# A change to a kernel

A Trainium2 kernel in raw Bass. Each change is traced through the code before it is run; then its result is given, and at the end why.

## The kernel

This version passes the check below. Parts that the changes do not touch are left out, as marked.

~~~python
import numpy as np
import concourse.bass as bass
from concourse import mybir
from contextlib import ExitStack
F32 = mybir.dt.float32
I32 = mybir.dt.int32
U32 = mybir.dt.uint32
ALU = mybir.AluOpType
ACT = mybir.ActivationFunctionType
AX = mybir.AxisListType
N = 64
P = 128
D = 128
STEPS = N - 2
HALF = N // 2
POINTS = (16, 28, 28)
MOST = max(POINTS)
PASSES = len(POINTS)
# ... lines 19 to 30 left out
C_GRID = C_PAIR + P
C_PT = C_GRID + POINTS[0]
C_DOWN = C_PT + MOST
C_J = C_DOWN + N
C_THR = C_J + 1
C_COLS = C_THR + N
def constants():
# ... lines 38 to 44 left out
    c[:, C_GRID:C_GRID + POINTS[0]] = (i[:, None] % N) * POINTS[0] + np.arange(1, POINTS[0] + 1)
    c[:, C_PT:C_PT + MOST] = np.arange(1, MOST + 1)
# ... lines 47 to 49 left out
    return c
class Count:
    def __init__(self, eng, sem):
        self.eng, self.sem, self.n = eng, sem, 0
    def inc(self, ins):
        self.n += 1
        ins.then_inc(self.sem, 1)
        return self.n
    def chain(self, ins):
        self.eng.wait_ge(self.sem, self.inc(ins))
        return self.n
class Events:
    MADE = dict(
        vector=["deg_ready", "dinv_diag", "lap_ready", "lap_sym", "lap_half_out", "lap_flipped", "tri_parts", "qb_low",
                "l1_scale", "lam_ready", "pivots_ready", "znorm2", "z_ready", "zt_ready", "x_ready0"]
        + [f"{n}{r + (n == 'x_ready')}" for r in range(REFINE) for n in ("ax_ready", "gdiag_ready", "sdiag_ready", "e_ready", "x_ready")]
        + ["ut_ready", "u_ready"],
        tensor=["dinv_rows", "lap_turned", "lap_half", "lap_whole", "tri_rows", "qb_gram", "pivots_moved", "z_turned", "u_first"]
        + [f"{n}{r}" for r in range(REFINE) for n in ("ax_made", "gram_ready", "s_ready", "grow_ready", "srow_ready", "x_next", "xt_next")]
        + ["w_ready", "blocks_ready", "turned_blocks_ready"],
        scalar=["deg_root", "l1_mean", "qt_ready", "l1_var", "l1_root", "znorm", "ut_blocks"],
    )
    def __init__(self, S):
        self.sem = {name: S(f"eig_{engine}_event") for engine, names in self.MADE.items() for name in names}
        self.place = {name: i + 1 for names in self.MADE.values() for i, name in enumerate(names)}
    def on(self, name):
        return self.sem[name], 1
    def at(self, name):
        return self.sem[name], self.place[name]
def eig_memory(sb, wide):
    m = {}
    for name, shape in dict(
        A=[N, N], AT=[P, N], rowsum=[P, 4], dinv=[P, 4], dd=[P, N], L=[N, N], H=[N, N],
        Ah=[P, N], QT=[N, N], Q=[N, N], c=[N, 8], AI=[N, 2 * N],
        T=[N, N], QA=[N, N], B=[N, N], VR=[N, N], VRT=[N, N], hjunk=[N, N], SS=[N, N], VV=[N, N], YY=[N, N], F=[N, N],
        PA=[N, N], PAT=[N, N], PB=[N, N], PBT=[N, N], WA=[N, N], WB=[N, N], YTN=[N, N],
        TB=[P, N], EB=[P, N], NE2=[P, N], lim=[P, 8], xs=[P, MOST], RC=[P, MOST], cnt=[P, MOST], below=[N, P],
        JX=[P, MOST], SG=[P, 4 * MOST],
# ... lines 88 to 94 stand in the diff
    size = HALF * MOST
# ... lines 96 to 101 stand in the diff
    trailing = N - 1 - k
    return trailing, trailing - 1
def tridiagonal_vector(nc, dve, S, E, C, m, ps):
    V, c, SS = nc.vector, m["c"], m["SS"]
    hd, hp, ha = S("hh_dve"), S("hh_pe"), S("hh_act")
    A = m["AI"][:, N:2 * N]
    unit = C[0:N, C_ID:C_ID + N]
    alpha, square, row = ps[0][0:N, 0:1], ps[0][0:N, 1:2], ps[5]
    sign, size, guarded, beta, inverse, root = (c[:, i:i + 1] for i in (0, 1, 2, 3, 6, 7))
    for k in range(STEPS):
        t, j = at_step(k)
        G, v, y = SS[:, k:k + 1], m["VV"][0:t, k:k + 1], m["YY"][0:t, k:k + 1]
        def done(n):
            dve.wait_ge(hd, k * ND + n)
        dve.wait_ge(hp, k * NP + 1)
        V.tensor_scalar(sign, alpha, 0.0, 2.0, ALU.is_ge, ALU.mult).then_inc(hd, 1)
        V.tensor_scalar(guarded, square, 1e-36, None, ALU.max).then_inc(hd, 1)
        done(1)
        V.scalar_tensor_tensor(out=size, in0=sign, scalar=-1.0, in1=alpha, op0=ALU.add, op1=ALU.mult).then_inc(hd, 1)
        done(3)
        dve.wait_ge(ha, k * NA + 1)
        V.scalar_tensor_tensor(out=beta, in0=root, scalar=size, in1=guarded, op0=ALU.mult, op1=ALU.add).then_inc(hd, 1)
        V.scalar_tensor_tensor(out=G, in0=sign, scalar=-1.0, in1=root, op0=ALU.add, op1=ALU.mult).then_inc(hd, 1)
        done(4)
        V.reciprocal(inverse, beta).then_inc(hd, 1)
        done(5)
        V.scalar_tensor_tensor(out=v, in0=unit[0:t, j:j + 1], scalar=SS[0:t, k:k + 1], in1=A[0:t, t:t + 1], op0=ALU.mult,
                               op1=ALU.add).then_inc(hd, 1)
        dve.wait_ge(hp, k * NP + 4)
        dve.wait_ge(ha, k * NA + 2)
        V.scalar_tensor_tensor(out=m["T"][0:t, 0:t], in0=row[0:t, 0:t], scalar=SS[0:t, k:k + 1],
                               in1=m["QA"][0:t, 0:t], op0=ALU.mult, op1=ALU.add).then_inc(hd, 1)
        done(7)
        V.tensor_tensor(y, v, inverse[0:t, :], ALU.mult).then_inc(hd, 1)
        done(9)
        V.scalar_tensor_tensor(out=m["B"][0:t, 0:t], in0=m["T"][0:t, 0:t], scalar=y,
                               in1=A[0:t, 0:t], op0=ALU.mult, op1=ALU.subtract).then_inc(hd, 1)
        done(10)
        dve.wait_ge(ha, k * NA + 4)
        V.scalar_tensor_tensor(out=m["hjunk"][0:t, 0:t], in0=m["B"][0:t, 0:t], scalar=1.0, in1=m["VR"][0:t, 0:t],
                               op0=ALU.mult, op1=ALU.mult, accum_out=c[0:t, 5:6]).then_inc(hd, 1)
# ... lines 143 to 145 left out
        V.scalar_tensor_tensor(out=A[0:t, 0:t], in0=m["VRT"][0:t, 0:t], scalar=c[0:t, 5:6], in1=m["B"][0:t, 0:t],
                               op0=ALU.mult, op1=ALU.subtract).then_inc(hd, 1)
        done(12)
def tridiagonal_tensor(nc, pe, S, E, C, m, ps):
# ... lines 150 to 152 left out
    unit = C[0:N, C_ID:C_ID + N]
    for k in range(STEPS):
        t, j = at_step(k)
        def from_column(out, rows, col, rhs):
            T.matmul(out, A[0:rows, col:col + 1].to_broadcast([rows, N]), rhs, start=True, stop=True).then_inc(hp, 1)
# ... lines 158 to 167 left out
def tridiagonal_scalar(nc, act, S, E, C, m, ps, t):
# ... lines 169 to 192 left out
def basis_tensor(nc, pe, S, E, C, m, ps):
    T = nc.tensor
    ident, flip = C[0:N, C_ID:C_ID + N], C[0:N, C_FLIP:C_FLIP + N]
    pe.wait_ge(S("hh_dve"), STEPS * ND)
    T.matmul(ps[7][0:N, 0:N], m["VV"], m["YY"], start=True, stop=True).then_inc(*E.on("qb_gram"))
    T.matmul(ps[5][0:N, 0:N], m["VV"], flip, start=True, stop=True)
    T.matmul(ps[5][0:N, N:2 * N], m["YY"], flip, start=True, stop=True).then_inc(S("qb_turned"), 1)
    pe.wait_ge(*E.at("qb_low"))
    T.transpose(ps[6][0:N, 0:N], m["PAT"], ident).then_inc(S("qb_turned"), 1)
    a, at, b, bt, w, x = m["PA"], m["PAT"], m["PB"], m["PBT"], m["WA"], m["WB"]
    for i in range(LEVELS):
        pe.wait_ge(S("qb_got"), 3 * i + 3)
        T.matmul(ps[5][0:N, 0:N], ident, w, start=True, stop=False)
        T.matmul(ps[5][0:N, 0:N], a, w, start=False, stop=True).then_inc(S("qb_level"), 1)
        if i + 1 < LEVELS:
            T.matmul(ps[6][0:N, 0:N], at, a, start=True, stop=True)
            T.matmul(ps[6][0:N, N:2 * N], a, at, start=True, stop=True).then_inc(S("qb_level"), 1)
        a, at, b, bt, w, x = b, bt, a, at, x, w
    pe.wait_ge(S("qb_got"), 3 * LEVELS + 1)
    T.matmul(ps[5][0:N, 0:N], ident, ident, start=True, stop=False)
    T.matmul(ps[5][0:N, 0:N], m["YTN"], w, start=False, stop=True).then_inc(S("qb_level"), 1)
def basis_scalar(nc, act, S, E, m, ps):
    F, got, level = nc.scalar, S("qb_got"), S("qb_level")
    act.wait_ge(S("qb_turned"), 1)
    F.copy(m["WA"], ps[5][0:N, 0:N]).then_inc(got, 1)
    F.activation(m["YTN"], ps[5][0:N, N:2 * N], ACT.Copy, scale=-1.0).then_inc(got, 1)
    act.wait_ge(S("qb_turned"), 2)
    F.copy(m["PA"], ps[6][0:N, 0:N]).then_inc(got, 1)
    into = [(m["PB"], m["PBT"], m["WB"]), (m["PA"], m["PAT"], m["WA"])]
    for i in range(LEVELS):
        p, pt, w = into[i % 2]
        act.wait_ge(level, 2 * i + 1)
        F.copy(w, ps[5][0:N, 0:N]).then_inc(got, 1)
        if i + 1 < LEVELS:
            act.wait_ge(level, 2 * i + 2)
            F.copy(p, ps[6][0:N, 0:N]).then_inc(got, 1)
            F.copy(pt, ps[6][0:N, N:2 * N]).then_inc(got, 1)
    act.wait_ge(level, 2 * LEVELS)
# ... lines 231 to 237 stand in the diff
    sect = S("sect_dve")
    for p, points in enumerate(POINTS):
        done = [sect_at(p)]
        TX, PV = m["TX"][p], m["PV"][p]
        xs, RC, JX, cnt = (m[n][:, 0:points] for n in ("xs", "RC", "JX", "cnt"))
        def link(ins):
            done[0] += 1
            ins.then_inc(sect, 1)
            dve.wait_ge(sect, done[0])
        places = C[:, C_PT:C_PT + points] if p else C[:, C_GRID:C_GRID + points]
        link(V.tensor_scalar(xs, places, lim[:, 4:5], lim[:, 3:4], ALU.mult, ALU.add))
        if p:
            dve.wait_ge(S("sect_sign"), p * HALF)
        link(V.tensor_tensor(TX, TB[:, 0:HALF].unsqueeze(2).to_broadcast([P, HALF, points]),
                             xs.unsqueeze(1).to_broadcast([P, HALF, points]), ALU.subtract))
        last = TX[:, 0, :]
        halves = (slice(0, points // 2), slice(points // 2, points))
        def step(ins):
            done[0] += 1
            ins.then_inc(sect, 1)
        for i in range(1, HALF):
            for h in halves:
                if i > 1:
                    dve.wait_ge(sect, done[0] - 1)
                step(V.reciprocal(RC[:, h], last[:, h]))
            for h in halves:
                dve.wait_ge(sect, done[0] - 1)
                step(V.scalar_tensor_tensor(out=PV[:, i, h], in0=RC[:, h], scalar=NE2[:, i - 1:i], in1=TX[:, i, h],
                                            op0=ALU.mult, op1=ALU.add))
            last = PV[:, i, :]
            if p == 1 and i == SCALE_AT:
                first_norm_scale(nc, dve, rest, S, E, t)
        dve.wait_ge(sect, done[0])
        link(V.reciprocal(RC[0:N, :], last[0:N, :]))
        link(V.tensor_scalar(JX[0:N, :], RC[0:N, :], NE2[0:N, HALF - 1:HALF], None, ALU.mult))
        link(V.tensor_copy(JX[N:P, :], last[N:P, :]))
        dve.wait_ge(S("sect_join"), p + 1)
        link(V.tensor_scalar(RC, ps[2][:, 0:points], 0.0, 2.0, ALU.is_ge, ALU.mult))
        dve.wait_ge(S("sect_added"), (p + 1) * HALF)
        link(V.tensor_tensor(cnt, RC, ps[0][:, 0:points], ALU.add))
        if p == 0:
            link(V.tensor_tensor(m["CMP"], cnt[0:N, :].unsqueeze(1).to_broadcast([N, N, points]),
                                 C[0:N, C_THR:C_THR + N].unsqueeze(2).to_broadcast([N, N, points]), ALU.is_ge))
            link(V.tensor_reduce(m["below"][:, 0:N], m["CMP"], AX.X, ALU.add))
            link(V.tensor_copy(m["below"][:, N:P], m["below"][:, 0:N]))
            dve.wait_ge(S("sect_grid"), 1)
            link(V.scalar_tensor_tensor(out=lim[:, 3:4], in0=ps[3][:, 0:1], scalar=lim[:, 4:5], in1=lim[:, 3:4],
# ... lines 285 to 294 stand in the diff
    applied = 0
    for p, points in enumerate(POINTS):
        for i in range(HALF):
            n = p * HALF + i
            act.wait_ge(S("sect_dve"), sect_at(p) + 2 + 4 * i)
            if n >= 4:
                act.wait_ge(S("sect_added"), n - 3)
            pivot = m["PV"][p][:, i, :] if i else m["TX"][p][:, 0, :]
            nc.scalar.activation(SG[:, n % 4, 0:points], pivot, ACT.Sign).then_inc(S("sect_sign"), 1)
            if p == 0 and i >= HALF - LATE_SUMS:
                first_norm_sum(nc, act, S, E, t, EARLY_SUMS + i - (HALF - LATE_SUMS))
            elif p * HALF + i > HALF + SCALE_AT + 2 and applied < N:
                first_norm_apply(nc, act, S, E, t, applied)
                applied += 1
        if p == 0:
            first_norm_root(nc, act, S, E, t)
    for q in range(applied, N):
        first_norm_apply(nc, act, S, E, t, q)
def sections_tensor(nc, pe, S, E, C, m, ps):
    T = nc.tensor
    pair = C[:, C_PAIR:C_PAIR + P]
    SG = m["SG"].rearrange("p (w q) -> p w q", w=4)
    for p, points in enumerate(POINTS):
        if p:
            pe.wait_ge(S("sect_dve"), sect_at(p))
        for i in range(HALF):
            n = p * HALF + i
            rows = P if i + 1 < HALF else N
            pe.wait_ge(S("sect_sign"), n + 1)
            T.matmul(ps[0][:, 0:points], pair[0:rows, :], SG[0:rows, n % 4, 0:points], start=(i == 0),
                     stop=(i == HALF - 1)).then_inc(S("sect_added"), 1)
        pe.wait_ge(S("sect_dve"), sect_at(p) + CHAIN + 3)
        T.matmul(ps[2][:, 0:points], pair, m["JX"][:, 0:points], start=True, stop=True).then_inc(S("sect_join"), 1)
        if p == 0:
            pe.wait_ge(S("sect_dve"), sect_at(p) + CHAIN + 8)
            T.matmul(ps[3][:, 0:1], m["below"], C[0:N, C_ONE:C_ONE + 1], start=True,
                     stop=True).then_inc(S("sect_grid"), 1)
def eig_vector(nc, dve, S, E, C, m, ps, t, rest):
    UB, UTB, AHB = t["UB"], t["UTB"], t["AHB"]
    V = nc.vector
    own = Count(dve, S("eig_dve"))
    ch = own.chain
    ident = C[0:N, C_ID:C_ID + N]
# ... lines 338 to 341 left out
    own.inc(V.tensor_reduce(rs[0:N, 0:1], A[:, :], AX.X, ALU.add))
    own.inc(V.tensor_reduce(rs[0:N, 1:2], AT[0:N, :], AX.X, ALU.add))
    ch(V.tensor_tensor(m["sq"][:, :], A[:, :], ident, ALU.mult))
    ch(V.tensor_reduce(rs[0:N, 2:3], m["sq"][:, :], AX.X, ALU.add))
# ... lines 346 to 371 left out
    ch(V.tensor_tensor(m["Ah"][N:P, :], AT[N:P, :], C[N:P, C_ID + N:C_ID + P], ALU.add))
# ... lines 373 to 375 left out
    ch(V.memset(AHB[:, :], 0.0))
    for h in (0, N):
        ch(V.tensor_tensor(AHB[h:h + N, h:h + N], m["Ah"][h:h + N, :], ps[0][h:h + N, N:2 * N], ALU.mult))
    ch(V.tensor_copy(m["AI"][:, 0:N], ident))
    dve.wait_ge(*E.at("lap_whole"))
    V.tensor_copy(m["AI"][:, N:2 * N], ps[1][0:N, 0:N]).then_inc(*E.on("lap_flipped"))
    dve.wait_ge(*E.at("lap_flipped"))
    tridiagonal_vector(nc, dve, S, E, C, m, ps)
    SS, AI, F = m["SS"], m["AI"], m["F"]
    dve.wait_ge(S("hh_dve"), STEPS * ND)
    V.tensor_tensor(m["sq"][:, :], AI[:, N:2 * N], ident, ALU.mult).then_inc(*E.on("tri_parts"))
    dve.wait_ge(*E.at("qb_gram"))
    V.scalar_tensor_tensor(out=m["PAT"], in0=ps[7][0:N, 0:N], scalar=-1.0, in1=C[0:N, C_LOW:C_LOW + N], op0=ALU.mult,
                           op1=ALU.mult).then_inc(*E.on("qb_low"))
    TB, EB, NE2, lim = m["TB"], m["EB"], m["NE2"], m["lim"]
    own.inc(V.memset(UB[:, :], 0.0))
    own.inc(V.memset(UTB[:, :], 0.0))
    ch(V.memset(EB[:, :], 0.0))
    ch(V.tensor_scalar(F[:, 0:STEPS], SS[:, 0:STEPS], 0.0, None, ALU.not_equal))
    ch(V.scalar_tensor_tensor(out=F[:, 0:STEPS], in0=ps[4][0:N, 0:STEPS], scalar=0.0, in1=F[:, 0:STEPS],
                              op0=ALU.is_equal, op1=ALU.mult))
    ch(V.tensor_scalar(F[:, 0:STEPS], F[:, 0:STEPS], -2.0, 1.0, ALU.mult, ALU.add))
    dve.wait_ge(*E.at("tri_rows"))
    tri = ps[1]
    own.inc(V.tensor_copy(TB[0:N, :], tri[0:N, 0:N][:, ::-1]))
    own.inc(V.tensor_copy(TB[N:P, :], tri[N:P, 0:N]))
    own.inc(V.tensor_scalar(EB[0:N, 0:STEPS], tri[0:N, N:N + STEPS], -1.0, None, ALU.mult))
    own.inc(V.tensor_copy(EB[0:N, STEPS:STEPS + 1], tri[0:N, N + STEPS:N + STEPS + 1]))
    own.inc(V.tensor_scalar(EB[N:P, 1:STEPS + 1], tri[N:P, N:N + STEPS][:, ::-1], -1.0, None, ALU.mult))
    ch(V.tensor_copy(EB[N:P, 0:1], tri[N:P, N + STEPS:N + STEPS + 1]))
    ch(V.tensor_tensor(NE2[:, :], EB[:, :], EB[:, :], ALU.mult))
    own.inc(V.tensor_scalar(m["NEB"], EB[0:N, :], -1.0, None, ALU.mult))
    ch(V.tensor_scalar(NE2[:, :], NE2[:, :], 1e-30, -1.0, ALU.max, ALU.mult))
    ch(V.tensor_reduce(lim[:, 0:1], TB[:, :], AX.X, ALU.max, apply_absolute_value=True))
    ch(V.tensor_reduce(lim[:, 1:2], EB[:, :], AX.X, ALU.max, apply_absolute_value=True))
    ch(V.scalar_tensor_tensor(out=lim[:, 2:3], in0=lim[:, 1:2], scalar=2.0, in1=lim[:, 0:1],
                              op0=ALU.mult, op1=ALU.add))
    ch(V.tensor_scalar(lim[:, 2:3], lim[:, 2:3], 1.001, 1e-20, ALU.mult, ALU.add))
# ... lines 414 to 425 stand in the diff
    V.tensor_scalar(m["PVC"][:, :], PV, BIG, -BIG, ALU.min, ALU.max).then_inc(*E.on("pivots_ready"))
    dve.wait_ge(*E.at("pivots_ready"))
    DF, DM, NEB = m["PVC"][0:N, :], m["DM"], m["NEB"]
    g, g2, oh, rf, rb = m["g"], m["g2"], m["onehot"], m["rf"], m["rb"]
    a = own.inc(V.reciprocal(rf[:, :], DF))
    b = own.inc(V.tensor_tensor(g[:, :], DF, TX[0:N, :], ALU.subtract))
    own.inc(V.memset(rb[:, 0:1], 0.0))
    dve.wait_ge(own.sem, a)
    a = own.inc(V.tensor_scalar(rf[:, :], rf[:, :], 1e18, -1e18, ALU.min, ALU.max))
    dve.wait_ge(*E.at("pivots_moved"))
    ch(V.tensor_copy(DM[:, :], ps[3][0:N, 0:N][:, ::-1]))
    own.inc(V.tensor_tensor(rf[:, 0:N], rf[:, 0:N], NEB[0:N, 0:N], ALU.mult))
    b = own.inc(V.tensor_tensor(g[:, :], g[:, :], DM[:, :], ALU.add))
    a = own.inc(V.reciprocal(rb[:, 1:N], DM[:, 1:N]))
    dve.wait_ge(own.sem, b)
    b = own.inc(V.tensor_tensor(g[:, :], g[:, :], g[:, :], ALU.mult))
    dve.wait_ge(own.sem, a)
    a = own.inc(V.tensor_scalar(rb[:, 1:N], rb[:, 1:N], 1e18, -1e18, ALU.min, ALU.max))
    dve.wait_ge(own.sem, b)
    b = own.inc(V.tensor_reduce(m["zc"][:, 0:1], g[:, :], AX.X, ALU.min))
    dve.wait_ge(own.sem, a)
    own.inc(V.tensor_tensor(rb[:, 1:N], rb[:, 1:N], NEB[0:N, 0:N - 1], ALU.mult))
    dve.wait_ge(own.sem, b)
    ch(V.scalar_tensor_tensor(out=g2[:, :], in0=g[:, :], scalar=m["zc"][:, 0:1], in1=C[0:N, C_DOWN:C_DOWN + N],
                              op0=ALU.is_le, op1=ALU.mult))
    ch(V.tensor_reduce(m["zc"][:, 1:2], g2[:, :], AX.X, ALU.max))
    ch(V.tensor_scalar(oh[:, :], g2[:, :], m["zc"][:, 1:2], None, ALU.is_equal))
    a = own.inc(V.tensor_tensor_scan(m["zf"][:, :], rb[:, :], oh[:, :], 0.0, ALU.mult, ALU.add))
    b = own.inc(V.tensor_tensor_scan(m["zb"][:, :][:, ::-1], rf[:, :][:, ::-1], oh[:, :][:, ::-1], 0.0, ALU.mult, ALU.add))
    Z = m["Z"]
    dve.wait_ge(own.sem, a)
    ch(V.tensor_tensor(m["zf"][:, :], m["zf"][:, :], oh[:, :], ALU.subtract))
    ch(V.tensor_tensor(Z[:, :], m["zf"][:, :], m["zb"][:, :], ALU.add))
    ch(V.tensor_scalar(Z[:, :], Z[:, :], 1e15, -1e15, ALU.min, ALU.max))
    V.scalar_tensor_tensor(out=m["sq"][:, :], in0=Z[:, :], scalar=1.0, in1=Z[:, :], op0=ALU.mult, op1=ALU.mult,
                           accum_out=m["zc"][:, 2:3]).then_inc(*E.on("znorm2"))
    dve.wait_ge(*E.at("znorm"))
    ch(V.reciprocal(m["zc"][:, 4:5], m["zc"][:, 3:4]))
    V.tensor_scalar(Z[:, :], Z[:, :], m["zc"][:, 4:5], None, ALU.mult).then_inc(*E.on("z_ready"))
    W, sc, sg = m["W"], m["sc"], m["sg"]
    cuts, after = slice(15, 48, 16), slice(16, 49, 16)
# ... lines 467 to 472 left out
    V.tensor_copy(m["X"][:, :], ps[5][0:N, 0:N]).then_inc(*E.on("x_ready0"))
    own.inc(V.tensor_copy(m["XT"][:, :], ps[6][0:N, N:2 * N]))
    own.inc(V.tensor_copy(m["Q"][:, :], ps[6][0:N, 0:N]))
    R, LD, num, den, zc = m["R"], m["LD"], m["num"], m["den"], m["zc"]
    mask = m["mask"].bitcast(U32)
    grow, srow = ps[7][0:N, 0:N], ps[5][0:N, 0:N]
    for r in range(REFINE):
        dve.wait_ge(*E.at(f"ax_made{r}"))
        V.tensor_copy(m["AX"][:, :], ps[1][0:N, 0:N]).then_inc(*E.on(f"ax_ready{r}"))
        dve.wait_ge(*E.at(f"gram_ready{r}"))
        V.scalar_tensor_tensor(out=m["sq"][:, :], in0=ident, scalar=1.0, in1=ps[0][0:N, 0:N], op0=ALU.mult, op1=ALU.mult,
                               accum_out=zc[:, 5:6]).then_inc(*E.on(f"gdiag_ready{r}"))
        a = own.inc(V.tensor_tensor(R[:, :], ident, ps[0][0:N, 0:N], ALU.subtract))
        dve.wait_ge(*E.at(f"gdiag_ready{r}"))
        b = own.inc(V.reciprocal(zc[:, 5:6], zc[:, 5:6]))
        dve.wait_ge(own.sem, a)
        own.inc(V.scalar_tensor_tensor(out=LD[:, :], in0=R[:, :], scalar=0.5, in1=ident, op0=ALU.mult, op1=ALU.add))
        dve.wait_ge(*E.at(f"s_ready{r}"))
        V.scalar_tensor_tensor(out=m["sq2"][:, :], in0=ident, scalar=1.0, in1=ps[2][0:N, 0:N], op0=ALU.mult, op1=ALU.mult,
                               accum_out=zc[:, 6:7]).then_inc(*E.on(f"sdiag_ready{r}"))
# ... lines 493 to 495 left out
        ch(V.tensor_copy(m["GR"][:, :], grow))
        ch(V.tensor_tensor(m["AX"][:, :], ps[2][0:N, 0:N], m["GR"][:, :], ALU.mult))
        ch(V.tensor_tensor(m["AX"][:, :], m["AX"][:, :], ident, ALU.add))
        dve.wait_ge(*E.at(f"srow_ready{r}"))
        a = own.inc(V.scalar_tensor_tensor(out=den[:, :], in0=m["GR"][:, :], scalar=zc[:, 7:8], in1=srow, op0=ALU.mult,
                                           op1=ALU.subtract))
        b = own.inc(V.scalar_tensor_tensor(out=num[:, :], in0=R[:, :], scalar=-1.0, in1=srow, op0=ALU.mult, op1=ALU.mult))
        dve.wait_ge(own.sem, a)
        a = own.inc(V.tensor_tensor(m["den2"][:, :], den[:, :], den[:, :], ALU.mult))
        dve.wait_ge(own.sem, b)
        b = own.inc(V.tensor_tensor(num[:, :], num[:, :], m["AX"][:, :], ALU.subtract))
        dve.wait_ge(own.sem, a)
        a = own.inc(V.tensor_scalar(m["inv"][:, :], m["den2"][:, :], 1.0 / BIG ** 2, None, ALU.add))
        dve.wait_ge(own.sem, b)
        b = own.inc(V.tensor_tensor(den[:, :], num[:, :], den[:, :], ALU.mult))
        dve.wait_ge(own.sem, a)
        a = own.inc(V.reciprocal(m["inv"][:, :], m["inv"][:, :]))
        c = own.inc(V.tensor_tensor(num[:, :], num[:, :], num[:, :], ALU.mult))
        dve.wait_ge(own.sem, a)
        own.inc(V.tensor_tensor(m["E0"][:, :], den[:, :], m["inv"][:, :], ALU.mult))
        dve.wait_ge(own.sem, c)
        ch(V.scalar_tensor_tensor(out=mask, in0=num[:, :], scalar=4.0, in1=m["den2"][:, :], op0=ALU.mult, op1=ALU.is_le))
        V.copy_predicated(LD[:, :], mask, m["E0"][:, :]).then_inc(*E.on(f"e_ready{r}"))
        dve.wait_ge(*E.at(f"x_next{r}"))
        V.tensor_copy(m["X"][:, :], ps[4][0:N, 0:N]).then_inc(*E.on(f"x_ready{r + 1}"))
        dve.wait_ge(*E.at(f"xt_next{r}"))
        own.inc(V.tensor_copy(m["XT"][:, :], ps[6][0:N, 0:N]))
# ... lines 523 to 526 left out
        if r == 1:
            ch(V.tensor_tensor(sc[:, 4:5], m["lim"][0:N, 0:1], m["lim"][0:N, 1:2], ALU.max))
            ch(V.tensor_scalar(sc[:, 4:5], sc[:, 4:5], 7e-7 / 2 ** 0.5, None, ALU.mult))
            ch(V.tensor_tensor(sc[:, 4:5], sc[:, 4:5], sc[:, 4:5], ALU.mult))
    heavy, tied, sign = m["picks"][:, 0:1], m["picks"][:, 1:2], sc[:, 8:9]
# ... lines 532 to 536 left out
    b = own.inc(V.scalar_tensor_tensor(out=m["sq"][:, 0:N // 2], in0=W[:, 0:N // 2], scalar=1.0, in1=W[:, 0:N // 2],
                                       op0=ALU.mult, op1=ALU.mult, accum_out=sc[:, 6:7]))
    dve.wait_ge(own.sem, a)
    a = own.inc(V.tensor_tensor(sc[:, 3:4], sc[:, 1:2], EB[0:N, 31:32], ALU.mult))
    own.inc(V.tensor_copy(sign, sc[:, 2:3]))
    dve.wait_ge(own.sem, b)
    b = own.inc(V.tensor_scalar(heavy, sc[:, 6:7], 0.5, None, ALU.is_gt))
    dve.wait_ge(own.sem, a)
    a = own.inc(V.scalar_tensor_tensor(out=tied, in0=sc[:, 3:4], scalar=sc[:, 3:4], in1=sc[:, 4:5], op0=ALU.mult,
                                       op1=ALU.is_gt))
    dve.wait_ge(own.sem, b)
    ch(V.copy_predicated(sign, heavy, sc[:, 0:1]))
    ch(V.copy_predicated(sign, tied, sc[:, 1:2]))
    ch(V.tensor_scalar(sc[:, 9:10], sign, 0.0, 2.0, ALU.is_lt, ALU.mult))
    twin = m["XT"].unsqueeze(1).to_broadcast([N, 2, N])
    V.scalar_tensor_tensor(out=m["UT2"].rearrange("p (h n) -> p h n", h=2), in0=twin, scalar=sc[:, 9:10], in1=twin,
                           op0=ALU.mult, op1=ALU.subtract).then_inc(*E.on("ut_ready"))
# ... lines 554 to 556 left out
def eig_tensor(nc, pe, S, E, C, m, ps):
    T = nc.tensor
    ident, ones, flip = C[0:N, C_ID:C_ID + N], C[0:N, C_ONE:C_ONE + P], C[0:N, C_FLIP:C_FLIP + N]
    twice = C[0:N, C_PAIR:C_PAIR + P]
# ... lines 561 to 567 left out
    pe.wait_ge(*E.at("lap_ready"))
    T.transpose(ps[1][0:N, 0:N], m["H"][:, :], ident).then_inc(*E.on("lap_turned"))
    pe.wait_ge(*E.at("lap_sym"))
    mm(ps[2][0:N, 0:N], m["L"][:, :], flip).then_inc(*E.on("lap_half"))
    pe.wait_ge(*E.at("lap_half_out"))
    mm(ps[1][0:N, 0:N], m["H"][:, :], flip).then_inc(*E.on("lap_whole"))
    tridiagonal_tensor(nc, pe, S, E, C, m, ps)
    pe.wait_ge(*E.at("tri_parts"))
    mm(ps[1][:, 0:N], ones, m["sq"])
    mm(ps[1][:, N:N + STEPS], twice, m["SS"][:, 0:STEPS])
    mm(ps[1][:, N + STEPS:N + STEPS + 1], m["AI"][0:1, N + 1:N + 2].to_broadcast([1, P]), ones[0:1, 0:1]
       ).then_inc(*E.on("tri_rows"))
    basis_tensor(nc, pe, S, E, C, m, ps)
    sections_tensor(nc, pe, S, E, C, m, ps)
    pe.wait_ge(*E.at("pivots_ready"))
    mm(ps[3][0:N, 0:N], C[:, C_ID + N:C_ID + P], m["PVC"][:, :]).then_inc(*E.on("pivots_moved"))
    pe.wait_ge(*E.at("qt_ready"))
    T.transpose(ps[6][0:N, 0:N], m["QT"][:, :], ident)
    pe.wait_ge(*E.at("z_ready"))
    T.transpose(ps[4][0:N, 0:N], m["Z"][:, :], ident).then_inc(*E.on("z_turned"))
    pe.wait_ge(*E.at("zt_ready"))
    mm(ps[6][0:N, N:2 * N], m["ZT"][:, :], m["QT"][:, :])
    mm(ps[5][0:N, 0:N], m["QT"][:, :], m["ZT"][:, :]).then_inc(*E.on("u_first"))
    for r in range(REFINE):
        pe.wait_ge(*E.at(f"x_ready{r}"))
        mm(ps[1][0:N, 0:N], m["L"][:, :], m["X"][:, :]).then_inc(*E.on(f"ax_made{r}"))
        mm(ps[0][0:N, 0:N], m["X"][:, :], m["X"][:, :]).then_inc(*E.on(f"gram_ready{r}"))
        pe.wait_ge(*E.at(f"ax_ready{r}"))
        mm(ps[2][0:N, 0:N], m["X"][:, :], m["AX"][:, :]).then_inc(*E.on(f"s_ready{r}"))
        pe.wait_ge(*E.at(f"gdiag_ready{r}"))
        mm(ps[7][0:N, 0:N], ones[:, 0:N], m["sq"][:, :]).then_inc(*E.on(f"grow_ready{r}"))
        pe.wait_ge(*E.at(f"sdiag_ready{r}"))
        mm(ps[5][0:N, 0:N], ones[:, 0:N], m["sq2"][:, :]).then_inc(*E.on(f"srow_ready{r}"))
        pe.wait_ge(*E.at(f"e_ready{r}"))
        mm(ps[4][0:N, 0:N], m["XT"][:, :], m["LD"][:, :]).then_inc(*E.on(f"x_next{r}"))
        mm(ps[6][0:N, 0:N], m["LD"][:, :], m["XT"][:, :]).then_inc(*E.on(f"xt_next{r}"))
    pe.wait_ge(*E.at(f"x_ready{REFINE}"))
    mm(ps[0][0:N, 0:N], m["X"][:, :], m["Q"][:, :]).then_inc(*E.on("w_ready"))
# ... lines 606 to 611 stand in the diff
    act.wait_ge(S("eig_dve"), 1)
    nc.scalar.activation(m["c"][:, 2:4], m["c"][:, 0:2], ACT.Sqrt).then_inc(*E.on("deg_root"))
    tridiagonal_scalar(nc, act, S, E, C, m, ps, t)
    basis_scalar(nc, act, S, E, m, ps)
    sections_scalar(nc, act, S, E, m, t)
    act.wait_ge(*E.at("znorm2"))
    nc.scalar.activation(m["zc"][:, 3:4], m["zc"][:, 2:3], ACT.Sqrt).then_inc(*E.on("znorm"))
    act.wait_ge(*E.at("turned_blocks_ready"))
    nc.scalar.copy(t["UTB"][0:N, 0:N], ps[2][0:N, 0:N]).then_inc(S("ut_half"), 1)
    nc.scalar.copy(t["UTB"][N:P, N:P], ps[2][N:P, 0:N]).then_inc(*E.on("ut_blocks"))
TILES = 16
PAIRS = 4
TOK = PAIRS * P
E8 = 8
HID0 = 341
CH0 = [(0, 128), (128, 128), (256, 85)]
CH1 = 4
EPS = 1e-5
GQ = 8
GROUPS = N // GQ
GT = GQ // PAIRS
TS = 256
TOKENS = TILES * TOK
NT = (2 * TOKENS + E8 * (TS - 1)) // TS
CAP = TOKENS + TS
ROW = P + 2
NOWHERE = 1 << 20
WB = (2 * HID0 + 3 * P, 2 * CH1 * P + CH1)
WST = (WB[0], WB[1] + P)
WSH = 2 * CH1 * P + CH1 + P
CHUNKS = (3, CH1)
BLOCKS = 10
SPLIT = (True, True)
PURE = -(-(TOKENS - E8 * (TS - 1)) // TS)
FIRSTS = (TOKENS + E8 * (TS - 1)) // TS
EARLY = 54
RING = 18
# ... lines 649 to 689 left out
def per_q(ap):
    return ap.unsqueeze(2).to_broadcast([P, GQ, E8])
# ... lines 692 to 697 left out
class Router:
    def __init__(self, nc, S, K, t, ps, layer):
        self.nc, self.S, self.K, self.t, self.layer = nc, S, K, t, layer
# ... lines 701 to 717 left out
    def choose(self, dve, own, g):
        V, r, s = self.nc.vector, self.t["rt"], self.s
# ... lines 720 to 726 left out
        own.chain(V.tensor_reduce(c["m1"], group(lg), AX.X, ALU.max))
        own.chain(V.tensor_tensor(group(r["a"]), group(lg), per_q(c["m1"]), ALU.is_equal))
# ... lines 729 to 731 left out
        own.chain(V.tensor_reduce(c["mx"], group(r["b"]), AX.X, ALU.max))
        own.chain(V.tensor_tensor(group(r["o1"]), group(r["b"]), per_q(c["mx"]), ALU.is_equal))
        own.chain(V.scalar_tensor_tensor(out=r["a"], in0=r["o1"], scalar=-1e30, in1=lg, op0=ALU.mult, op1=ALU.add))
        own.chain(V.tensor_reduce(c["m2"], group(r["a"]), AX.X, ALU.max))
        V.tensor_tensor(c["d"], c["m2"], c["m1"], ALU.subtract).then_inc(s("gap"), 1)
        own.chain(V.tensor_tensor(group(r["b"]), group(r["a"]), per_q(c["m2"]), ALU.is_equal))
        own.chain(V.tensor_tensor(r["b"], r["b"], w8, ALU.mult))
        own.chain(V.tensor_reduce(c["mx"], group(r["b"]), AX.X, ALU.max))
        own.chain(V.tensor_tensor(group(r["o2"]), group(r["b"]), per_q(c["mx"]), ALU.is_equal))
# ... lines 741 to 746 left out
        V.tensor_tensor(by_expert(e), by_expert(e), self.t["carry"][:, g, :].unsqueeze(2).to_broadcast(
# ... lines 748 to 769 left out
    def place(self, dve, own, g):
        V, r, s, c = self.nc.vector, self.t["rt"], self.s, self.t["rc"]
# ... lines 772 to 777 left out
        dve.wait_ge(own.sem, n1)
        with self.nc.allow_low_precision(reason="whole numbers below 2**24"):
            V.tensor_reduce(self.t["slot"][:, 0, qs], group(r["a"]), AX.X, ALU.add).then_inc(s("slots"), 1)
            dve.wait_ge(own.sem, n2)
            V.tensor_reduce(second[:, qs], group(r["b"]), AX.X, ALU.add).then_inc(s("slots"), 1)
    def gates(self, dve, own, g):
        V, r, s, c = self.nc.vector, self.t["rt"], self.s, self.t["rc"]
        qs = slice(g * GQ, (g + 1) * GQ)
        dve.wait_ge(s("exp"), self.past("exp", (g + 1) * (2 - self.layer)))
        if self.layer == 0:
            own.chain(V.tensor_reduce(c["m1"], group(r["x"]), AX.X, ALU.add))
# ... lines 789 to 794 left out
        V.tensor_copy(self.t["pay"][:, qs, P + 1], c["m1"]).then_inc(own.sem, 1); own.n += 1
        own.chain(V.tensor_tensor(self.t["gate2"][:, qs], c["m1"], c["e2"], ALU.mult))
        V.nop().then_inc(s("gates"), 1)
    def scatter(self, pool, g, xs, ready):
# ... lines 799 to 801 left out
        for q in range(g * GQ, (g + 1) * GQ):
            self.send(q, 0, xs).then_inc(self.s("sent"), 16)
# ... lines 804 to 809 left out
    def send(self, q, k, xs):
        return self.nc.gpsimd.indirect_dma_start(
            out=xs, out_offset=bass.IndirectOffsetOnAxis(ap=self.t["slot"][:, k, q:q + 1], axis=0),
            in_=self.t["pay"][:, q, :], in_offset=None, bounds_check=E8 * CAP - 1, oob_is_err=False)
    def all_sent(self, eng):
        eng.wait_ge(self.s("sent"), sum(SENT[:self.layer + 1]))
    def table(self, dve, own):
        V, K, c, S, s = self.nc.vector, self.K, self.t["rc"], self.S, self.s
# ... lines 818 to 824 left out
        def each_part(ap):
            return ap.unsqueeze(1).to_broadcast([P, parts, E8])
# ... lines 827 to 839 left out
        own.chain(V.tensor_tensor(cmp, count.unsqueeze(2).to_broadcast([P, n, 32]),
                                  iota.unsqueeze(1).to_broadcast([P, n, 32]), ALU.is_gt))
        own.chain(V.tensor_reduce(k, cmp, AX.X, ALU.add))
# ... lines 843 to 852 left out
        own.chain(V.scalar_tensor_tensor(out=m, in0=end, scalar=j, in1=m, op0=ALU.is_gt, op1=ALU.mult))
# ... lines 854 to 859 left out
        own.chain(V.tensor_reduce(tb["v"], k, AX.X, ALU.add))
        V.tensor_scalar(tb["diag"], self.t["ident"], tb["v"], None, ALU.mult).then_inc(s("limits"), 1)
        with self.nc.allow_low_precision(reason="whole numbers below 2**24"):
            V.tensor_reduce(self.t["first"], u, AX.X, ALU.add).then_inc(s("first"), 1)
            own.chain(V.tensor_reduce(self.t["expert"], e, AX.X, ALU.add))
# ... lines 865 to 868 left out
        V, K, s = self.nc.vector, self.K, self.s
# ... lines 870 to 873 left out
    def second_slots(self, own, ahead, base, step, look):
        V, second = self.nc.vector, self.t["second"]
# ... lines 876 to 878 left out
        own.chain(V.tensor_tensor(look, second.unsqueeze(2).to_broadcast([P, N, E8]),
                                  base.unsqueeze(1).to_broadcast([P, N, E8]), ALU.is_ge))
        own.chain(V.tensor_tensor(look, look, step.unsqueeze(1).to_broadcast([P, N, E8]), ALU.mult))
        own.chain(V.tensor_reduce(self.t["after"], look, AX.X, ALU.add))
# ... lines 883 to 895 left out
def norm_sums(V, dve, own, t, x, eps_sem):
    for q in range(PAIRS):
        n = own.inc(V.bn_stats(t["bn"][:, q, :], x[:, q, :]))
    dve.wait_ge(own.sem, n)
    for q in range(PAIRS):
        n = own.inc(V.bn_aggr(t["mv"][:, q, :], t["bn"][:, q, :]))
    dve.wait_ge(own.sem, n)
    V.tensor_scalar(t["sd"][:, 0, :], t["mv"][:, :, 1], EPS, None, ALU.add).then_inc(eps_sem, 1)
def first_norm_sum(nc, act, S, E, t, i):
    A, X, l = nc.scalar, t["X"], t["l1"]
    if i == 0:
        act.wait_ge(S("x_in"), 32)
    if i < N:
        if i >= PAIRS:
            act.wait_ge(S("l1_sum"), i - PAIRS + 1)
        A.activation(t["junk"][:, i % PAIRS, :], X[:, i, :], ACT.Identity, accum_out=l["sum"][:, i:i + 1]
                     ).then_inc(S("l1_sum"), 1)
    elif i == N:
        act.wait_ge(S("l1_sum"), N)
        A.activation(l["nm"], l["sum"], ACT.Copy, scale=-1.0 / D).then_inc(*E.on("l1_mean"))
        act.wait_ge(*E.at("l1_mean"))
    else:
# ... lines 918 to 920 left out
        A.activation(t["junk"][:, q % PAIRS, :], X[:, q, :], ACT.Square, bias=l["nm"][:, q:q + 1],
                     accum_out=l["sq"][:, q:q + 1]).then_inc(S("l1_sq"), 1)
# ... lines 923 to 928 left out
def first_norm_scale(nc, dve, own, S, E, t):
    V, l = nc.vector, t["l1"]
    dve.wait_ge(*E.at("l1_root"))
    own.chain(V.reciprocal(l["inv"], l["root"]))
    V.tensor_tensor(l["off"], l["nm"], l["inv"], ALU.mult).then_inc(*E.on("l1_scale"))
def first_norm_apply(nc, act, S, E, t, q):
# ... lines 935 to 937 left out
    nc.scalar.activation(t["mixed"][:, q, 0:P], t["X"][:, q, :], ACT.Identity, bias=l["off"][:, q:q + 1],
                         scale=l["inv"][:, q:q + 1]).then_inc(S("l1_done"), 1)
# ... lines 940 to 1015 left out
    V, X = nc.vector, t["X"]
# ... lines 1017 to 1043 left out
def clear_rows(nc, pool, S, zeros, xs):
# ... lines 1045 to 1047 left out
    blocks = xs.rearrange("r c -> (r c)").rearrange("(n p x) -> n p x", p=P, x=ZERO)
# ... lines 1049 to 1054 left out
def gnn0_pool(nc, pool, S, t, route, xs):
# ... lines 1056 to 1066 left out
    for g in range(GROUPS):
        route.scatter(pool, g, xs, ready)
# ... lines 1069 to 1074 left out
def experts_sp(nc, sp, S, t, route, xs, planes):
# ... lines 1076 to 1080 left out
    for j in range(NT):
        if route.split and j == PURE:
            sp.wait_ge(S("route_sent_second"), 16 * N * sum(SPLIT[:layer + 1]))
# ... lines 1084 to 1088 left out
        sp.dma_start(t["xin"][j % 4], xs[bass.ds(at, TS), :].rearrange("(p h) c -> p (h c)", h=2)
# ... lines 1090 to 1092 left out
def experts_pool(nc, pool, S, t, route, xs, planes):
# ... lines 1094 to 1108 left out
    if route.split:
        pool.wait_ge(S("route_second"), sum(SPLIT[:layer + 1]))
        route.mark_second(pool)
        for q in range(N):
            route.send(q, 1, xs).then_inc(S("route_sent_second"), 16)
# ... lines 1114 to 1118 left out
def experts_dve(nc, dve, own, S, t, ps, route):
# ... lines 1120 to 1122 left out
    V, W = nc.vector, t["W"]
# ... lines 1124 to 1132 left out
    def turned(j):
        dve.wait_ge(s(f"xin{j % 4}"), past(f"xin{j % 4}", 16 * (j // 4 + 1)))
        V.copy_predicated(t["goal"][:, 2 * j:2 * j + 2], t["real"][:, j, :],
# ... lines 1136 to 1140 left out
    def finish(j):
        y = ps[4 + j % 2][:, 0:TS].rearrange("p (h c) -> p h c", h=2)
        gate = t["xin"][j % 4].rearrange("p (h c) -> p h c", h=2)[:, :, P + 1:P + 2].to_broadcast([P, 2, P])
        dve.wait_ge(s("down"), past("down", CHUNKS[layer] * (j + 1)))
        if layer == 1:
            dve.wait_ge(s("b2"), j + 1)
            b2 = t["wst"][j % 2][:, WB[1]:WST[1]].unsqueeze(1).to_broadcast([P, 2, P])
# ... lines 1148 to 1270 left out
    V = nc.vector
# ... lines 1272 to 1336 left out
    V = nc.vector
# ... lines 1338 to 1368 left out
    V = nc.vector
# ... lines 1370 to 1473 left out
def gnn1_dve(nc, dve, own, S, t, ps, route):
    V, X = nc.vector, t["X"]
# ... lines 1476 to 1487 left out
    for s in range(A1_STEPS):
# ... lines 1489 to 1516 left out
        if s == 2:
# ... lines 1518 to 1520 left out
            own.chain(V.tensor_tensor(b2, b2, t["WS"][:, 2 * CH1 * P + CH1:WSH].unsqueeze(1).to_broadcast([P, E8, P]),
# ... lines 1522 to 1530 left out
def gnn1_pool(nc, pool, S, t, route, xs):
# ... lines 1532 to 1535 left out
    for g in range(GROUPS):
        route.scatter(pool, g, xs, ready)
def last_dve(nc, dve, S, t):
    V = nc.vector
# ... lines 1540 to 1548 left out
def build(nc, d, out, scratch):
    with ExitStack() as ctx:
# ... lines 1551 to 1553 left out
        def S(name):
            if name not in sems:
                sems[name] = ctx.enter_context(nc.semaphore(name))
            return sems[name]
        xs, planes = scratch
        ps = [ctx.enter_context(nc.psum_tensor(f"bank{i}", [P, 512], F32)) for i in range(8)]
        C = sb("consts", [P, C_COLS])
        K = sb("kroute", [P, K_COLS])
        small = sb("small", [P, SMALL])
        X = sb("X", [P, N, D])
        U1 = sb("u1", [P, TOKENS])
# ... lines 1565 to 1568 left out
        t = dict(X=X, W=W, ident=C[:, C_ID:C_ID + P], ones=C[:, C_ONE:C_ONE + P])
# ... lines 1570 to 1585 left out
        carry = sb("carry", [P, sum(ways) * (GROUPS + 1) * E8])
# ... lines 1587 to 1589 left out
        real = ctx.enter_context(nc.sbuf_tensor("real", [P, 2, 2 * NT], U32))
# ... lines 1591 to 1629 left out
        t["l1"] = {n: u[15][:, k * N:(k + 1) * N] for k, n in enumerate(("sum", "nm", "sq", "var", "root", "inv", "off"))}
# ... lines 1631 to 1638 left out
        def layer_view(layer):
            v = dict(t)
            lo, w = sum(ways[:layer]), ways[layer]
# ... lines 1642 to 1649 left out
        E = Events(S)
        block = ctx.enter_context(nc.Block())
        @block.sync
        def _(sp):
            sp.dma_start(C[:, :], d["consts"]).then_inc(S("const_in"), 16)
# ... lines 1655 to 1663 left out
            experts_sp(nc, sp, S, views[0], routes[0], xs, planes[0])
# ... lines 1665 to 1670 left out
            experts_sp(nc, sp, S, views[1], routes[1], xs, planes[1])
            fetch_second(sp, S, t, planes[1], 1)
        @block.tensor
        def _(pe):
            eig_tensor(nc, pe, S, E, C, m, ps)
# ... lines 1676 to 1678 left out
            routes[0].spread_limits(pe)
            experts_pe(nc, pe, S, views[0], ps, 0)
            mix_pe(nc, pe, S, t, ps)
            out_pe(nc, pe, S, t, ps)
            gnn1_pe(nc, pe, S, t, ps, routes[1])
            experts_pe(nc, pe, S, views[1], ps, 1)
        @block.vector
        def _(dve):
            own = Count(dve, S("dve_own"))
            eig_vector(nc, dve, S, E, C, m, ps, t, own)
            dve.wait_ge(S("small_in"), 16)
            dve.wait_ge(S("kroute_in"), 16)
            for layer in range(2):
                w = 2 if SPLIT[layer] else 1
                own.chain(nc.vector.tensor_copy(views[layer]["carry"][:, 0, :].rearrange("p (k e) -> p k e", e=E8),
                                                K[:, K_CARRY:K_CARRY + E8].unsqueeze(1).to_broadcast([P, w, E8])))
            gnn0_dve(nc, dve, own, S, t, ps, routes[0])
            routes[0].table(dve, own)
            routes[0].real_rows(dve, own)
            experts_dve(nc, dve, own, S, views[0], ps, routes[0])
            mix_dve(nc, dve, own, S, t)
            batch_norm_dve(nc, dve, own, S, t, 1, 2, t["bnh"], t["g1"], t["be1"], t["bn1"])
            out_dve(nc, dve, S, t, ps)
            batch_norm_dve(nc, dve, own, S, t, 2, 1, t["bno"], t["g2"], t["be2"], t["bn2"])
            gnn1_dve(nc, dve, own, S, t, ps, routes[1])
            experts_dve(nc, dve, own, S, views[1], ps, routes[1])
            last_dve(nc, dve, S, t)
        @block.scalar
        def _(act):
            eig_scalar(nc, act, S, E, C, m, ps, t)
            gnn0_act(nc, act, S, t, ps, routes[0])
            experts_act(nc, act, S, views[0], ps, 0)
            mix_act(nc, act, S, t, ps)
            batch_norm_act(nc, act, S, t, 1, 2)
            out_act(nc, act, S, t)
            batch_norm_act(nc, act, S, t, 2, 1)
            gnn1_act(nc, act, S, t, ps, routes[1])
            experts_act(nc, act, S, views[1], ps, 1)
# ... lines 1717 to 1722 stand in the diff
            for T in range(TILES):
                add_plane(nc.gpsimd, pool, S, t, 0, T, "late", 8)
            gnn1_pool(nc, pool, S, t, routes[1], xs)
            experts_pool(nc, pool, S, views[1], routes[1], xs, planes[1])
            last_store(pool, S, t, out)
def kernel(x, adj, L0_gnn_W1, L0_gnn_b1, L0_gnn_W2, L0_gnn_b2, L0_ffn_router_w, L0_ffn_w1, L0_ffn_w2, L0_ffn_w3,
           L1_gnn_W1, L1_gnn_b1, L1_gnn_g1, L1_gnn_be1, L1_gnn_W2, L1_gnn_b2, L1_gnn_g2, L1_gnn_be2,
           L1_ffn_Wr, L1_ffn_W1s, L1_ffn_b1s, L1_ffn_W2s, L1_ffn_b2s, L1_ffn_W1p, L1_ffn_b1p, L1_ffn_W2p, L1_ffn_b2p):
    import concourse.bacc as bacc
    from concourse.bass_utils import run_bass_kernel_spmd
    A = np.asarray
    def column(a, n=1):
        return A(a).reshape(n, P).T
    def rows(a):
        a = A(a)
        return a.reshape(-1, P, a.shape[-1]).transpose(1, 0, 2).reshape(P, -1)
    small = dict(
        w1g0=A(L0_gnn_W1), w2g0=A(L0_gnn_W2), b1g0=column(L0_gnn_b1), wr0=A(L0_ffn_router_w).T, wr1=A(L1_ffn_Wr),
        w1g1=A(L1_gnn_W1).T, b1g1=column(L1_gnn_b1, 2), w2g1=rows(A(L1_gnn_W2).T), b2g1=column(L1_gnn_b2),
        g1=column(L1_gnn_g1, 2), be1=column(L1_gnn_be1, 2), g2=column(L1_gnn_g2), be2=column(L1_gnn_be2),
        b2row=np.tile(A(L0_gnn_b2).reshape(1, P), (P, PAIRS)),
    )
    w0 = np.zeros((P, E8, WB[0]), np.float32)
    w0[:, :, 0:HID0] = A(L0_ffn_w1).transpose(2, 0, 1)
    w0[:, :, HID0:2 * HID0] = A(L0_ffn_w3).transpose(2, 0, 1)
    for c, (a, w) in enumerate(CH0):
        w0[0:w, :, 2 * HID0 + c * P:2 * HID0 + (c + 1) * P] = A(L0_ffn_w2)[:, :, a:a + w].transpose(2, 0, 1)
    w1 = np.zeros((P, E8, WB[1]), np.float32)
    w1[:, :, 0:CH1 * P] = A(L1_ffn_W1p).transpose(1, 0, 2)
    w1[:, :, CH1 * P:2 * CH1 * P] = A(L1_ffn_W2p).reshape(E8, CH1, P, P).transpose(2, 0, 1, 3).reshape(P, E8, CH1 * P)
    w1[:, :, 2 * CH1 * P:2 * CH1 * P + CH1] = A(L1_ffn_b1p).reshape(E8, CH1, P).transpose(2, 0, 1)
    ws = np.concatenate([A(L1_ffn_W1s), rows(L1_ffn_W2s), column(L1_ffn_b1s, CH1),
                         np.broadcast_to(A(L1_ffn_b2s).reshape(1, P), (P, P))], 1)
    arrays = dict(
        consts=constants(), kroute=route_constants(), x=A(x), adj=A(adj), adjT=A(adj).T,
        small=np.concatenate([small[n] for n in SM], 1), w0=w0.reshape(P, -1), w1=w1.reshape(P, -1), ws=ws,
        b2p=np.broadcast_to(A(L1_ffn_b2p).reshape(1, E8 * P), (P, E8 * P)),
    )
# ... lines 1761 to 1764 left out
    xs = nc.dram_tensor("rows", (E8 * CAP, ROW), F32).ap()
    planes = [nc.dram_tensor(f"planes{n}", (2 * TOKENS, D), F32).ap() for n in range(2)]
    build(nc, d, out.rearrange("q r d -> r q d"), (xs, planes))
    r = run_bass_kernel_spmd(nc, [arrays], core_ids=[0])
    return r.results[0]["out"].reshape(2 * N, N, D)
~~~

## The check

Each version is built for the chip and then run in the instruction-level simulator with its race detector on. The run must end, and the outputs must be finite and agree with the reference within bounds. A version can fail by a data race, a semaphore race, a deadlock, NaN or inf, wrong values, a read of memory that it has not written, or a refusal by the build. The simulator fills memory that was never written with NaN and refuses most reads of bytes that still belong to an earlier tile.

## Change 1, to the kernel above

~~~diff
--- before.py
+++ after.py
@@ -88,7 +88,7 @@
         TX1=[P, N], PV1=[P, N],
         PVC=[P, N], DM=[N, N], g=[N, N], g2=[N, N], onehot=[N, N], rf=[N, N], rb=[N, N], zf=[N, N], zb=[N, N],
         Z=[N, N], ZT=[N, N], sq=[N, N], zc=[N, 8],
-        X=[N, N], XT=[N, N], R=[N, N], AX=[N, N], LD=[N, N], den=[N, N], num=[N, N], E0=[N, N], mask=[N, N], GR=[N, N], sq2=[N, N], den2=[N, N], inv=[N, N], NEB=[N, N], picks=[N, 2],
+        X=[N, N], XT=[N, N], R=[N, N], AX=[N, N], LD=[N, N], den=[N, N], num=[N, N], E0=[N, N], mask=[N, N], GR=[N, N], sq2=[N, N], den2=[N, N], inv=[N, N], NEB=[N, N], picks=[N, 2], chosen=[P, MOST],
         W=[N, N], sg=[N, 12], sc=[N, 24], UT2=[N, P],
     ).items():
         m[name] = sb("eg_" + name, shape)
@@ -96,6 +96,8 @@
     m["picks"] = m["picks"].bitcast(U32)
     m["TX"] = [wide[:, 0:HALF * q].rearrange("p (i q) -> p i q", i=HALF) for q in POINTS]
     m["PV"] = [wide[:, size:size + HALF * q].rearrange("p (i q) -> p i q", i=HALF) for q in POINTS]
+    m["chosen"] = m["chosen"].bitcast(U32)
+    m["PICK"] = wide[:, 2 * size:2 * size + (HALF - 1) * POINTS[-1]].rearrange("p (i q) -> p i q", i=HALF - 1)
     m["CMP"] = wide[0:N, 2 * size:2 * size + N * POINTS[0]].rearrange("p (j q) -> p j q", j=N)
     return m
 def at_step(k):
@@ -231,7 +233,7 @@
     F.copy(m["QT"], ps[5][0:N, 0:N]).then_inc(*E.on("qt_ready"))
 CHAIN = 2 + 4 * (HALF - 1)
 def sect_at(p):
-    return sum(CHAIN + (10 if n == 0 else 8) for n in range(p))
+    return sum(CHAIN + (10 if n == 0 else 8 if n + 1 < PASSES else 6) for n in range(p))
 def sections_vector(nc, dve, S, E, C, m, ps, t, rest):
     V = nc.vector
     TB, NE2, lim = m["TB"], m["NE2"], m["lim"]
@@ -285,10 +287,11 @@
                                         op0=ALU.mult, op1=ALU.add))
         else:
             link(V.tensor_scalar(RC, cnt, C[:, C_J:C_J + 1], None, ALU.is_ge, ALU.add, accum_out=lim[:, 5:6]))
-            link(V.scalar_tensor_tensor(out=lim[:, 3:4], in0=lim[:, 5:6], scalar=lim[:, 4:5], in1=lim[:, 3:4],
-                                        op0=ALU.mult, op1=ALU.add))
-        closer = 1.0 / (POINTS[p + 1] + 1) if p + 1 < PASSES else 0.5
-        link(V.tensor_scalar(lim[:, 4:5], lim[:, 4:5], closer, None, ALU.mult))
+            if p + 1 < PASSES:
+                link(V.scalar_tensor_tensor(out=lim[:, 3:4], in0=lim[:, 5:6], scalar=lim[:, 4:5], in1=lim[:, 3:4],
+                                            op0=ALU.mult, op1=ALU.add))
+        if p + 1 < PASSES:
+            link(V.tensor_scalar(lim[:, 4:5], lim[:, 4:5], 1.0 / (POINTS[p + 1] + 1), None, ALU.mult))
         assert done[0] == sect_at(p + 1), done
 def sections_scalar(nc, act, S, E, m, t):
     SG = m["SG"].rearrange("p (w q) -> p w q", w=4)
@@ -414,12 +417,22 @@
     ch(V.tensor_scalar(lim[:, 3:4], lim[:, 2:3], -1.0, None, ALU.mult))
     ch(V.tensor_scalar(lim[:, 4:5], lim[:, 2:3], 2.0 / (N * POINTS[0] + 1), None, ALU.mult))
     sections_vector(nc, dve, S, E, C, m, ps, t, rest)
-    V.tensor_tensor(lim[:, 6:7], lim[:, 4:5], lim[:, 3:4], ALU.add).then_inc(*E.on("lam_ready"))
+    TX, PV, RC = m["TX1"], m["PV1"], m["RC"]
+    points = POINTS[-1]
+    ch(V.tensor_scalar(lim[:, 5:6], lim[:, 5:6], 1.0, None, ALU.max))
+    ch(V.tensor_scalar(m["chosen"], C[:, C_PT:C_PT + points], lim[:, 5:6], None, ALU.is_equal))
+    own.inc(V.tensor_scalar(RC[:, 0:points], C[:, C_PT:C_PT + points], lim[:, 5:6], None, ALU.is_equal))
+    dve.wait_ge(S("sect_blank"), 1)
+    a = own.inc(V.copy_predicated(m["PICK"], m["chosen"].unsqueeze(1).to_broadcast([P, HALF - 1, points]),
+                                  m["PV"][-1][:, 1:HALF, :]))
+    V.scalar_tensor_tensor(out=m["JX"][:, 0:points], in0=m["xs"][:, 0:points], scalar=1.0, in1=RC[:, 0:points], op0=ALU.mult,
+                           op1=ALU.mult, accum_out=lim[:, 6:7]).then_inc(*E.on("lam_ready"))
+    dve.wait_ge(own.sem, a)
+    own.inc(V.tensor_reduce(PV[:, 1:HALF], m["PICK"], AX.X, ALU.add))
     dve.wait_ge(*E.at("lam_ready"))
-    TX, PV, RC = m["TX1"], m["PV1"], m["RC"]
     ch(V.tensor_scalar(TX, TB[:, :], lim[:, 6:7], None, ALU.subtract))
-    ch(V.tensor_copy(PV[:, 0:1], TX[:, 0:1]))
-    for i in range(1, N):
+    own.inc(V.tensor_copy(PV[:, 0:1], TX[:, 0:1]))
+    for i in range(HALF, N):
         ch(V.reciprocal(RC[:, 0:1], PV[:, i - 1:i]))
         ch(V.scalar_tensor_tensor(out=PV[:, i:i + 1], in0=RC[:, 0:1], scalar=NE2[:, i - 1:i], in1=TX[:, i:i + 1],
                                   op0=ALU.mult, op1=ALU.add))
@@ -606,6 +619,9 @@
     pe.wait_ge(*E.at("ut_ready"))
     mm(ps[1][:, 0:N], m["UT2"][:, :], ident).then_inc(*E.on("blocks_ready"))
     mm(ps[2][:, 0:N], twice, m["UT2"][:, 0:N]).then_inc(*E.on("turned_blocks_ready"))
+def eig_pool(nc, pool, S, m):
+    pool.wait_ge(S("sect_dve"), sect_at(1))
+    nc.gpsimd.memset(m["PICK"], 0.0).then_inc(S("sect_blank"), 1)
 def eig_scalar(nc, act, S, E, C, m, ps, t):
     act.wait_ge(S("const_in"), 16)
     act.wait_ge(*E.at("deg_ready"))
@@ -1717,6 +1733,7 @@
         @block.gpsimd
         def _(pool):
             clear_rows(nc, pool, S, PAY[:, 0:ZERO], xs)
+            eig_pool(nc, pool, S, m)
             gnn0_pool(nc, pool, S, t, routes[0], xs)
             experts_pool(nc, pool, S, views[0], routes[0], xs, planes[0])
             pool.wait_ge(S("early_add"), TILES)
~~~

### Trace

1. The hunks in order.
   - `eig_memory` adds `chosen=[P, MOST]` (28 fp32 columns, 112 bytes per partition).
   - It views `chosen` as U32, and it adds `PICK`, a [P, 31, 28] view of `wide` at column `2 * size`.
   - `sect_at` gives the last pass 6 extra counts instead of 8.
   - `sections_vector` drops the last pass's updates of `lim[:, 3:4]` and `lim[:, 4:5]`.
   - `eig_vector` takes lambda from `xs` and the first 32 pivots from the section's `PV`. It touches `chosen`, `RC`, `JX`, `PICK`, `PV1`, `lim[:, 5:7]`, `sect_blank`, `lam_ready` and `eig_dve`.
   - The pivot loop now starts at HALF.
   - `eig_pool` is new: one memset of PICK after `sect_dve`, incrementing `sect_blank`.
   - The gpsimd block calls it between `clear_rows` and `gnn0_pool`.

2. Extents. HALF = 32 and MOST = 28, so size = 896. TX covers columns 0..895 and PV covers 896..1791. PICK takes 31 * 28 = 868 columns, 1792..2659. CMP takes 64 * 16 = 1024 columns, 1792..2815, on partitions 0..63. PICK also needs partitions 64..127 at those columns. `wide` is sliced with `[:, ...]` for TX and PV over P partitions, so they exist. What else may live there is in left-out lines. Growth in `eig_memory` is 112 bytes per partition.

3. Counts. CHAIN = 2 + 4*31 = 126.
   - Pass 0: xs 1, TX 2, the steps up to 126, reciprocal 127, JX 128, copy 129, RC 130, cnt 131, CMP 132, below 133, its copy 134, `lim[:, 3:4]` 135, `lim[:, 4:5]` 136. `sect_at(1)` = 136.
   - Pass 1: 126, then three links to 129, RC 130, cnt 131, the accumulating count 132, the two updates 134. `sect_at(2)` = 270.
   - Pass 2 ends at the accumulating count, 132. `sect_at(3)` = 402.
   - The assert `done[0] == sect_at(p + 1)` holds each time. PE and ACT use `sect_at(0..2)`, which are unchanged.

4. Could Pool's memset hit live CMP data? `pool.wait_ge(S("sect_dve"), sect_at(1))` asks for 136. CMP is written at 132 and read at 133, and every link waits on itself. Only DVE increments `sect_dve` in the printed lines, so 136 means the CMP read has finished. DVE takes `dve.wait_ge(S("sect_blank"), 1)` before it writes PICK. Both directions are ordered.

5. Can the Pool wait close a cycle? Pool blocks until pass 0 ends, and DVE needs `sect_blank` only after pass 2. For a cycle, the work up to pass 0 would have to need something `gnn0_pool` gives. The printed ACT work there waits on the loads `const_in` and `x_in` and on counts raised by DVE, PE and ACT themselves: `deg_ready`, `eig_dve`, `qb_turned`, `qb_level`, `l1_sum`, `l1_mean` and section counts. The body of `gnn0_pool` is left out, and nothing printed forms a loop.

6. Meaning of the selection. `lim[:, 5:6]` counts points with `cnt >= C_J`, and those are the lowest points because the count of positive pivots falls with x. With n = 12, the eigenvalue lies between xs point 12 and point 13. `C_PT` holds 1..28, so `is_equal` 12 marks the twelfth column. With n = 0, the max with 1.0 marks column 1. Exactly one column is marked. Lambda becomes an end of the bracket instead of its middle, off by at most about 2/(1025*29*29) = 2.3e-6 of the radius. The twisted solve and the refinement follow, so that looks tolerable.

7. Are the picked pivots the same recurrence? The section computes `RC * NE2[:, i-1:i] + TX[:, i, h]` for i = 1..31 on all 128 partitions. The removed loop computed the same with the chosen lambda. PICK is zero except in the chosen column, so `tensor_reduce` over X on [P, 31, 28] gives [P, 31], which matches `PV[:, 1:HALF]`. Position 0 comes from TX. The loop then starts at i = 32 and reads `PV[:, 31:32]`. Unmarked columns holding large or infinite pivots are never copied.

8. Operand legality. `chosen` is a U32 view written by a comparison, as `mask` is. Its middle dimension is broadcast with step 0 as a source. All operands are in SBUF and start at partition 0, so the quadrant hang described in the Trainium skill's VectorE page does not arise. The Pool memset touches no PSUM.

9. JX is overwritten by the lambda instruction. Its PE reader is the third join matmul, and `dve.wait_ge(S("sect_join"), p + 1)` with p = 2 asked for 3 before pass 2 finished. That reader is done.

10. Now the new DVE sequence, with eig_dve counts relative to k:
    - max, k+1, waited.
    - `ch(... m["chosen"] ...)`, k+2, waited.
    - `own.inc(V.tensor_scalar(RC[:, 0:points], ...))`, k+3, not waited.
    - `dve.wait_ge(S("sect_blank"), 1)`.
    - `a = own.inc(V.copy_predicated(...))`, k+4, not waited.
    - `V.scalar_tensor_tensor(out=m["JX"]..., in1=RC[:, 0:points], ...)`, which reads RC.
    - `dve.wait_ge(own.sem, a)`, only now.

    Does any wait between the RC write and the RC read cover k+3? The last own wait before the read is k+2. `sect_blank` comes from Pool, whose only wait is `sect_dve` 136, long before the RC write, so it carries no order from it. No wait covers k+3.

11. Does queue order close that? The Trainium skill's VectorE page says that DRAIN does not make a same-engine read after write safe. It also reports that one intervening DVE op removed the stale read when measured, and here the 868-element copy_predicated sits between. Silicon would therefore probably read correct values. A detector that works from completion semaphores still sees a write and a read of RC's 28 columns without an edge. The surrounding code waits at this same distance: in the refinement loop, R is written, a reciprocal follows, then `dve.wait_ge(own.sem, a)` stands before LD reads R. The section loop likewise waits for `done[0] - 1`. The accesses remain unordered.

12. The remaining neighbours. The reduce reads PICK after `a`, so that is ordered, and that wait also covers RC, though too late. `ch(V.tensor_scalar(TX, ...))` waits for the full count, the reduce included. The copy to `PV[:, 0:1]` is not waited, but the first loop read is column 31, and the next `ch` covers the copy. The loop's first write to `RC[:, 0:1]` follows the `lam_ready` wait, so the lambda read has finished.

13. Weighing. Counts, extents, Pool ordering, the pivot recurrence and the selection all hold on the printed lines. The one open access is RC, written at k+3 and read by the lambda instruction with no wait on it. It has the same form on every schedule, and it is met before anything downstream. The doubt is whether the detector accepts one intervening instruction as order. The forecast is a data race on RC inside VectorE.

Verdict before the run: it fails with a data race (chance of passing: 35 in 100).

### Result

The version failed with a data race.

~~~text
RaceCondition: Single-core race (core 0)
READ(u1) without proper synchronization with prior op WRITE(u1) which is DVE instruction #1208, but this READ is only synchronized with DVE instructions through #1207.
Prior Instruction I-11168 : DVE TensorScalarPtr wait:S[eig_dve]>=52 out=[dt.float32@u1_set+1972:[[8192, 128], [1, 28]]] in=[dt.float32@consts_set+528:[[685, 128], [1, 28]], dt.float32@u1_set+1941:[[8192, 128], [1, 1]]] op0=AluOpType.is_equal reverse0=False op1=AluOpType.bypass reverse1=False apply_transpose=False is_tensor_scalar_addr=False is_scalar_tensor_tensor=False is_tensor_tensor_scan=False negate_second_output=False  update:S[eig_dve]++1
Current Instruction I-11171 : DVE TensorScalarPtr out=[dt.float32@u1_set+2156:[[8192, 128], [1, 28]], dt.float32@u1_set+1942:[[8192, 128], [1, 1]]] in=[dt.float32@u1_set+1944:[[8192, 128], [1, 28]], 1, dt.float32@u1_set+1972:[[8192, 128], [1, 28]]] op0=AluOpType.mult reverse0=False op1=AluOpType.mult reverse1=False apply_transpose=False is_tensor_scalar_addr=False is_scalar_tensor_tensor=True is_tensor_tensor_scan=False negate_second_output=False  update:S[eig_vector_event]++1
~~~

## Trying a fix

Step 10 found this: I-11168, DVE #1208, waits for `eig_dve` 52 (k+2) and writes `RC` at u1+1972; its increment makes 53. I-11171 reads it, synchronized only through #1207. Waiting for 53 at the write supplies the edge; `PICK` and the pivot copy already have theirs.

~~~diff
--- before.py
+++ after.py
@@ -422,5 +422,5 @@
     ch(V.tensor_scalar(lim[:, 5:6], lim[:, 5:6], 1.0, None, ALU.max))
     ch(V.tensor_scalar(m["chosen"], C[:, C_PT:C_PT + points], lim[:, 5:6], None, ALU.is_equal))
-    own.inc(V.tensor_scalar(RC[:, 0:points], C[:, C_PT:C_PT + points], lim[:, 5:6], None, ALU.is_equal))
+    ch(V.tensor_scalar(RC[:, 0:points], C[:, C_PT:C_PT + points], lim[:, 5:6], None, ALU.is_equal))
     dve.wait_ge(S("sect_blank"), 1)
     a = own.inc(V.copy_predicated(m["PICK"], m["chosen"].unsqueeze(1).to_broadcast([P, HALF - 1, points]),
~~~

`ch` increments `eig_dve` exactly as `own.inc` did and then waits for that count, so the lambda instruction finds `RC` complete and no later count moves. The wait depends only on VectorE's own instruction, so it adds no cycle. What remains open is hidden so far: other users of `wide` under `PICK` on partitions 64 to 127, likely in left-out lines, and the accuracy of lambda at a bracket end. A pass is more likely than not. Chance of passing: 77 in 100.

The patched version passed the check.

The run confirms the repair: `ch` waits for the write's own count before going on, so the race is cured; it was not run on a chip. The forecast's open points, the unseen users of `wide` and the accuracy of lambda, caused no failure in this check. The order is slightly more than needed: a wait on that count after `copy_predicated` would do.

## Why change 1 failed

The checker's message carries the deciding rule: even on one engine, a read needs synchronization that covers the earlier write. Before the change, lambda was computed from `lim[:, 4:5]` and `lim[:, 3:4]`, which `link` had waited for, and `RC` was not among its inputs.

On a chip the harm is doubtful: by the Trainium skill's VectorE page, one intervening DVE op removed the stale read when measured, though the page does not treat DRAIN as a visibility fence.

The trace in hindsight. The forecast was right. Steps 10 and 11 decided it, and both hold. Recounted, the totals 136, 270 and 402, the `PICK` range 1792..2659 and the bracket of about 2.3e-6 hold too. One detail of step 1 is false: the section's `PV` supplies 31 pivots, positions 1 to 31, and position 0 is copied from `TX1`, as step 7 says. Step 13's open doubt is settled: an intervening operation does not count as order for the detector. Steps 2 and 5 leaned on left-out lines, namely the other users of `wide` and the body of `gnn0_pool`. The tolerance for the bracket end in step 6 was a judgement. The patched version keeps all of these unchanged, so within the check they did no harm.

To carry over. When a VectorE instruction is issued with `own.inc` and no wait follows it, find the first later use of the bytes it writes. Check that a wait that covers that write's count stands before the use. Another engine's semaphore serves only if its increment is itself ordered after the write, and an instruction in between does not satisfy the checker.
